# A change to a kernel

A Trainium2 kernel in Tile for eight cores. Each change is traced through the code before it is run; then its result is given, and at the end why.

## The inputs

The reference program's inputs, by name, type and shape, before any split over the cores:

~~~text
x: bfloat16 [32, 512, 64]
adj: bfloat16 [512, 512]
L0_gnn_weight_self: bfloat16 [64, 64]
L0_gnn_weight_neighbor: bfloat16 [64, 64]
L0_gnn_bias: bfloat16 [64]
L1_gnn_net_params: bfloat16 [8192]
L2_gnn_W: bfloat16 [64, 64]
L2_gnn_a: bfloat16 [128]
L3_gnn_Wh: bfloat16 [8, 64, 128]
L3_gnn_bh: bfloat16 [8, 128]
L3_gnn_W_out: bfloat16 [1024, 64]
L3_gnn_b_out: bfloat16 [64]
~~~

## The kernel

This version passes the check below.

~~~python
from concourse import mybir, bass
from concourse.masks import make_identity
F32 = mybir.dt.float32
BF = mybir.dt.bfloat16
F16 = mybir.dt.float16
AF = mybir.ActivationFunctionType
ALU = mybir.AluOpType
AX = mybir.AxisListType
P = 128
T = 4
N = 512
F = 64
H = 8
D = 128
NB = 4
BIG2 = -9000000000000000.0
BIG3 = -1e16
def input_shard_spec():
    return {"x": (("core_a", "core_b", "hbm"), None, None)}
def kernel(tc, ins, outs):
    nc = tc.nc
    V, S, G, PE = nc.vector, nc.scalar, nc.gpsimd, nc.tensor
    out = outs[0]
    with (
        tc.sbuf_pool(name="const", bufs=1) as cp,
        tc.sbuf_pool(name="state", bufs=1) as sp,
        tc.sbuf_pool(name="work", bufs=2) as wp,
        tc.sbuf_pool(name="small", bufs=4) as mp,
        tc.psum_pool(name="ps_s", bufs=5) as ps_s,
        tc.psum_pool(name="ps_a", bufs=2) as ps_a,
        tc.psum_pool(name="ps_o", bufs=1) as ps_o,
    ):
        S.preload_act_table_set("natural_log_exp_and_others")
        adjn = wp.tile([P, T, N], BF, name="pts", bufs=4)
        nc.sync.dma_start(out=adjn[:], in_=ins["adj"][:, :].rearrange("(p t) m -> p t m", t=T))
        xin = cp.tile([P, NB, T, F], BF, name="xin")
        nc.gpsimd.dma_start(out=xin[:], in_=ins["x"][:, :, :].rearrange("b (p t) f -> p b t f", t=T))
        idf = cp.tile([P, P], F32, name="idf")
        make_identity(nc, idf[:])
        idb = cp.tile([P, P], BF, name="idb")
        G.tensor_copy(idb[:], idf[:])
        idh = cp.tile([P, P], F16, name="idh")
        G.tensor_copy(idh[:], idf[:])
        bWs = cp.tile([P, 2, F], BF, name="bWs")
        bWn = cp.tile([P, 2, F], BF, name="bWn")
        bW1 = cp.tile([P, 2, 2, F], BF, name="bW1")
        V.memset(bWs[:], 0.0)
        V.memset(bWn[:], 0.0)
        V.memset(bW1[:], 0.0)
        npv = ins["L1_gnn_net_params"][:].rearrange("(l f g) -> f l g", l=2, f=F)
        WhP = cp.tile([P, H // 2, D], BF, name="WhP")
        WhZ = cp.tile([P, H // 2, 2, D], BF, name="WhZ")
        G.memset(WhZ[:], 0.0)
        wv = ins["L3_gnn_Wh"][:, :, :].rearrange("(i two) c d -> two c i d", two=2)
        b0 = cp.tile([1, 2, F], BF, name="b0")
        b0v = ins["L0_gnn_bias"][:].rearrange("(o f) -> o f", o=1)
        for h in range(2):
            sl = slice(h * F, (h + 1) * F)
            nc.sync.dma_start(out=bWs[sl, h, :], in_=ins["L0_gnn_weight_self"][:, :])
            nc.sync.dma_start(out=bWn[sl, h, :], in_=ins["L0_gnn_weight_neighbor"][:, :])
            nc.sync.dma_start(out=b0[:, h, :], in_=b0v)
        for h in range(2):
            nc.sync.dma_start(out=bW1[h * F:(h + 1) * F, :, h, :], in_=npv)
        W2 = cp.tile([F, F], BF, name="W2")
        nc.sync.dma_start(out=W2[:], in_=ins["L2_gnn_W"][:, :])
        a2 = cp.tile([F, 2], BF, name="a2")
        with nc.allow_non_contiguous_dma("small"):
            nc.sync.dma_start(out=a2[:], in_=ins["L2_gnn_a"][:].rearrange("(k f) -> f k", k=2))
        for h in range(2):
            nc.sync.dma_start(out=WhP[h * F:(h + 1) * F, :, :], in_=wv[h])
            nc.sync.dma_start(out=WhZ[h * F:(h + 1) * F, :, h, :], in_=wv[h])
        bhn = cp.tile([H, D], BF, name="bhn")
        nc.sync.dma_start(out=bhn[:], in_=ins["L3_gnn_bh"][:, :])
        Wout = cp.tile([P, H, F], BF, name="Wout")
        nc.sync.dma_start(out=Wout[:], in_=ins["L3_gnn_W_out"][:, :].rearrange("(h d) f -> d h f", h=H))
        bout = cp.tile([P, F], BF, name="bout")
        nc.sync.dma_start(out=bout[:], in_=ins["L3_gnn_b_out"][:].rearrange("(o f) -> o f", o=1).to_broadcast([P, F]))
        ones = cp.tile([1, P], BF, name="ones")
        V.memset(ones[:], 1.0)
        eps = cp.tile([P, 1], F32, name="eps")
        V.memset(eps[:], 1e-5)
        adjv = adjn[:].rearrange("p t (q j) -> p t j q", j=T)
        adjT = cp.tile([P, T, N], BF, name="adjT")
        for j in range(T):
            pt = ps_s.tile([P, 2 * N], BF, name="pq")
            for t in range(T):
                PE.transpose(pt[:, t * P:(t + 1) * P], adjv[:, t, j, :], idb[:])
            S.copy(adjT[:, j, :], pt[:, 0:N])
        adjp = cp.tile([P, T, N], BF, name="adjp")
        mask3 = wp.tile([P, T, N], F16, name="p", bufs=3)
        mask3b = cp.tile([P, T, N], BF, name="mask3b")
        adjm = cp.tile([P, T, N], BF, name="adjm")
        mb2 = cp.tile([P, T, N], BF, name="mb2")
        nid = cp.tile([P, P], BF, name="nid")
        W2T = cp.tile([P, 2, F], BF, name="W2T")
        wa1 = cp.tile([P, 2, N], F16, name="wa1")
        wa2 = cp.tile([P, 2, P], F16, name="wa2")
        bhT = cp.tile([P, H], F32, name="bhT")
        crow = cp.tile([1, F], BF, name="crow")
        M = cp.tile([P, H // 2, F], BF, name="M")
        A = cp.tile([P, H // 2, P], BF, name="A")
        G.memset(A[:], 0.0)
        rhs = [[cp.tile([P, 8, N], F16, name="rhs%d%d" % (k, e)) for e in range(2)] for k in range(2)]
        Z = [[cp.tile([P, N], BF, name="z%d%d" % (k, e)) for e in range(2)] for k in range(2)]
        for t in range(T):
            G.tensor_copy(adjp[:, t, :].rearrange("p (j q) -> p j q", j=T), adjv[:, t])
        G.tensor_scalar(mask3[:], adjp[:], 0.0, None, ALU.is_equal)
        G.tensor_scalar(mb2[:], adjp[:], 0.0, BIG2, ALU.is_le, ALU.mult)
        def setup_l2():
            G.memset(W2T[:], 0.0)
            G.memset(wa1[:], 0.0)
            W2d = wp.tile([F, 2, F], BF, name="W2d", bufs=1)
            G.tensor_copy(W2d[:], W2[:].unsqueeze(1).to_broadcast([F, 2, F]))
            pt = ps_s.tile([P, 2 * N], BF, name="pq")
            PE.transpose(pt[:, 0:F], W2d[:].rearrange("o k f -> o (k f)"), idb[0:F, 0:F])
            S.copy(W2T[0:F, 0, :], pt[0:F, 0:F])
            S.copy(W2T[F:P, 1, :], pt[F:P, 0:F])
            pa = ps_s.tile([P, N], F32, name="pq")
            PE.matmul(pa[:, 0:2], W2d[:].rearrange("o k f -> o (k f)"), a2[:], start=True, stop=True)
            wac = mp.tile([P, 2], F32, name="wac", bufs=1)
            S.copy(wac[:], pa[:, 0:2])
            G.memset(wa2[:], 0.0)
            for b in range(2):
                sl = slice(b * F, (b + 1) * F)
                G.tensor_copy(wa2[sl, b, :], wac[sl, 1:2].to_broadcast([F, P]))
                G.tensor_copy(wa1[sl, b, :], wac[sl, 0:1].to_broadcast([F, N]))
        def setup_l3():
            V.tensor_scalar(nid[:], idf[:], BIG3, None, ALU.mult)
            for k in range(2):
                for e in range(2):
                    dst = slice(F, P) if e == 0 else slice(0, F)
                    rv = rhs[k][e][dst, :, :].rearrange("p (t o) n -> p t o n", o=2)
                    for o in range(2):
                        nc.sync.dma_start(out=rv[:, :, o, :], in_=mask3[o * F:(o + 1) * F, :, :])
                    lo = F if e == 0 else 0
                    V.tensor_copy(Z[k][e][dst, :].rearrange("p (k n) -> p k n", n=F),
                                  nid[dst, lo:lo + F].unsqueeze(1).to_broadcast([F, 8, F]))
            G.tensor_copy(mask3b[:], mask3[:])
            G.tensor_tensor(adjm[:], adjp[:], mask3b[:], ALU.add)
            pt = ps_s.tile([P, 2 * N], BF, name="pq")
            PE.transpose(pt[:, 0:H], bhn[:], idb[0:H, 0:H])
            bhb = mp.tile([P, H], BF, name="bhb", bufs=1)
            V.tensor_copy(bhb[:], pt[:, 0:H])
            V.tensor_scalar(bhT[:], pt[:, 0:H], 0.99, None, ALU.mult)
            pa = ps_s.tile([P, N], F32, name="pq")
            for h in range(H):
                PE.matmul(pa[0:1, 0:F], bhb[:, h:h + 1], Wout[:, h, :], start=(h == 0), stop=(h == H - 1))
            V.tensor_scalar(crow[:], pa[0:1, 0:F], 0.01, None, ALU.mult)
            pt = ps_s.tile([P, 2 * N], BF, name="pq")
            for i in range(H // 2):
                PE.transpose(pt[:, i * P:(i + 1) * P], WhP[:, i, :], idb[:])
            wt = wp.tile([P, N], BF, name="wt", bufs=1)
            V.tensor_copy(wt[:], pt[:, 0:N])
            pa = ps_s.tile([P, N], F32, name="pq")
            pm = ps_s.tile([P, N], F32, name="pq")
            for h in range(H):
                w = wt[:, h * F:(h + 1) * F]
                PE.matmul(pa[0:F, h * F:(h + 1) * F], w, w, start=True, stop=True)
                PE.matmul(pm[(h % 2) * F:(h % 2 + 1) * F, (h // 2) * F:(h // 2 + 1) * F], w, Wout[:, h, :], start=True, stop=True)
            V.tensor_copy(A[0:F].rearrange("c i d -> c (i d)"), pa[0:F, :])
            V.tensor_scalar(M[:].rearrange("p i f -> p (i f)"), pm[:, 0:H // 2 * F], 0.01, None, ALU.mult)
        def layernorm(xv, hv, nb):
            for _ in ln_steps(xv, hv, nb):
                pass
        def ln_steps(xv, hv, nb):
            g = nb * T
            st = mp.tile([P, g, 6], F32, name="ln_s")
            mv = mp.tile([P, nb, T, 2], F32, name="ln_m")
            for b in range(nb):
                for t in range(T):
                    V.bn_stats(st[:, b * T + t, :], xv[:, b, t, :])
            for b in range(nb):
                for t in range(T):
                    V.bn_aggr(mv[:, b, t, :], st[:, b * T + t, :])
            yield
            lv = mp.tile([P, g], F32, name="ln_l")
            S.activation(lv[:].rearrange("p (b t) -> p b t", t=T), mv[:, :, :, 1], AF.Ln, bias=eps[:])
            r = mp.tile([P, g], F32, name="ln_r")
            S.activation(r[:], lv[:], AF.Exp, scale=-0.5)
            c = wp.tile([P, g, F], F32, name="ln_c")
            (V if nb > 1 else G).tensor_tensor(c[:].rearrange("p (b t) f -> p b t f", t=T), xv,
                            mv[:, :, :, 0:1].to_broadcast([P, nb, T, F]), ALU.subtract)
            yield
            for b in range(nb):
                V.scalar_tensor_tensor(hv[:, b], c[:, b * T:(b + 1) * T, :], 0.0,
                                       r[:, b * T:(b + 1) * T].unsqueeze(2).to_broadcast([P, T, F]), ALU.max, ALU.mult)
            yield
        def transpose_pair(src, dst, idn, dt):
            pt = ps_a.tile([P, 2 * N], dt, name="pa")
            for t in range(T):
                PE.transpose(pt[:, t * P:(t + 1) * P], src[:, t, :], idn[:])
            S.copy(dst[:], pt[:, 0:N])
        def normalise(u, dst):
            V.tensor_tensor(dst, u.po[:, :, 0:F], u.r[:].unsqueeze(2).to_broadcast([P, T, F]), ALU.mult)
        def adj_mul(h):
            pa = ps_a.tile([P, N], F32, name="pa")
            for j in range(T):
                PE.matmul(pa[:], h[:, j, :], adjT[:, j, :], start=(j == 0), stop=(j == T - 1))
            return pa
        def prologue(k):
            xv = xin[:, 2 * k:2 * k + 2]
            yield
            h = wp.tile([P, T, 2, F], F16, name="h")
            layernorm(xv, h[:].rearrange("p t b f -> p b t f"), 2)
            h2d = h[:].rearrange("p t b f -> p t (b f)")
            hT = wp.tile([P, N], F16, name="hT")
            transpose_pair(h2d, hT, idh, F16)
            pa = adj_mul(h2d)
            ts = wp.tile([P, N], F16, name="ts")
            S.copy(ts[:], pa[:])
            po = ps_s.tile([P, T, 2, F], F32, name="pq")
            for t in range(T):
                o = po[:, t].rearrange("p b f -> p (b f)")
                PE.matmul(o, hT[:, t * P:(t + 1) * P], bWs[:].rearrange("p b f -> p (b f)"), start=True, stop=False)
                PE.matmul(o, ts[:, t * P:(t + 1) * P], bWn[:].rearrange("p b f -> p (b f)"), start=False, stop=False)
                PE.matmul(o, ones[:], b0[:].rearrange("p b f -> p (b f)"), start=False, stop=True)
            x1 = sp.tile([P, 2, T, F], F32, name="x1_%d" % k)
            V.tensor_tensor(x1[:], xv, po[:].rearrange("p t b f -> p b t f"), ALU.add)
            yield
            h = wp.tile([P, T, 2, F], F16, name="h")
            layernorm(x1[:], h[:].rearrange("p t b f -> p b t f"), 2)
            pa = adj_mul(h[:].rearrange("p t b f -> p t (b f)"))
            ts = wp.tile([P, N], F16, name="ts")
            S.copy(ts[:], pa[:])
            po = ps_s.tile([P, T, 2, F], F32, name="pq")
            for t in range(T):
                PE.matmul(po[:, t].rearrange("p b f -> p (b f)"), ts[:, t * P:(t + 1) * P],
                          bW1[:, 0].rearrange("p b f -> p (b f)"), start=True, stop=True)
            yield
            z = wp.tile([P, T, P], BF, name="z")
            S.activation(z[:], po[:].rearrange("p t b f -> p t (b f)"), AF.Relu)
            pa = adj_mul(z)
            tz = wp.tile([P, N], BF, name="tz")
            S.copy(tz[:], pa[:])
            po = ps_s.tile([P, T, 2, F], F32, name="pq")
            for t in range(T):
                PE.matmul(po[:, t].rearrange("p b f -> p (b f)"), tz[:, t * P:(t + 1) * P],
                          bW1[:, 1].rearrange("p b f -> p (b f)"), start=True, stop=True)
            x2 = sp.tile([P, 2, T, F], F32, name="x2_%d" % k)
            for b in range(2):
                V.scalar_tensor_tensor(x2[:, b], po[:, :, b, :], 0.0, x1[:, b], ALU.max, ALU.add)
            yield
            h = wp.tile([P, T, 2, F], F16, name="h")
            layernorm(x2[:], h[:].rearrange("p t b f -> p b t f"), 2)
            hT = wp.tile([P, N], F16, name="hT")
            transpose_pair(h[:].rearrange("p t b f -> p t (b f)"), hT, idh, F16)
            po = ps_s.tile([P, T, 2, F], F32, name="pq")
            for t in range(T):
                PE.matmul(po[:, t].rearrange("p b f -> p (b f)"), hT[:, t * P:(t + 1) * P],
                          W2T[:].rearrange("p b f -> p (b f)"), start=True, stop=True)
            wh = wp.tile([P, 2, T, F + 1], F16, name="wh")
            G.memset(wh[:, :, :, F:F + 1], 1.0)
            S.copy(wh[:, :, :, 0:F].rearrange("p b t f -> p t b f"), po[:])
            x3 = sp.tile([P, 2, T, F], F32, name="x3_%d" % k)
            st[k] = (x2, hT, wh, x3)
            yield
        tasks = {}
        def add(slot, fn, prio=3):
            tasks.setdefault(slot, []).append((prio, fn))
        taken = set()
        used = set()
        def free(g):
            while g in used:
                g += 1
            used.add(g)
            return g
        def add_back(u, g, rv, done):
            while taken & {g, g + 1, g + 2, g + 3}:
                g += 1
            taken.update((g, g + 1, g + 2, g + 3))
            def av(ts):
                if 0 in ts:
                    u.po = ps_o.tile([P, T, F + 1], F32, name="po")
                for t in ts:
                    for j in range(T):
                        PE.matmul(u.po[:, t, :], u.pts[:, t * T + j, :], rv()[:, j, :], start=(j == 0), stop=(j == T - 1))
            add(g, lambda: av((0, 1)))
            add(g + 1, lambda: av((2, 3)))
            def rec():
                u.r = mp.tile([P, T], F32, name="rec")
                V.reciprocal(u.r[:], u.po[:, :, F])
            add(g + 3, rec, 0)
            add(g + 3, done, 2)
            return g
        def add_transpose(u, g, dma, lag=8):
            if dma:
                def go():
                    u.pts = wp.tile([P, T * T, P], F16, name="pts", bufs=4)
                    nc.sync.dma_start_transpose(out=u.pts[:], in_=u.p[:].rearrange("p t m -> p (t m)"))
                add(g, go, 2)
                return g + lag
            def half(v):
                if v == 0:
                    u.pts = wp.tile([P, T * T, P], F16, name="pts", bufs=4)
                pt = ps_s.tile([P, 2 * N], F16, name="pq")
                for c in range(8):
                    t, j = 2 * v + c // T, c % T
                    PE.transpose(pt[:, c * P:(c + 1) * P], u.p[:, t, j * P:(j + 1) * P], idh[:])
                dv = u.pts[:, 8 * v:8 * v + 8, :].rearrange("p c n -> p (c n)")
                if v:
                    S.copy(dv, pt[:])
                else:
                    V.tensor_copy(dv, pt[:])
            add(g, lambda: half(0))
            add(g + 2, lambda: half(1))
            return g + 3
        class Obj:
            pass
        def soft(u, t):
            if t == 0:
                u.p = wp.tile([P, T, N], F16, name="p", bufs=3)
            pq = u.pq[t]
            mx = mp.tile([P, 1], F32, name="mx", bufs=8)
            V.tensor_tensor_reduce(pq[:], pq[:], adjm[:, t, :], 1.0, -3.0e38, ALU.mult, ALU.max, mx[:])
            nm = mp.tile([P, 1], F32, name="nm", bufs=8)
            G.tensor_scalar(nm[:], mx[:], -1.0, None, ALU.mult)
            S.activation(u.p[:, t, :], pq[:], AF.Exp, bias=nm[:])
        LEAD = 2
        def l2_unit(b, g, dma):
            u = Obj()
            x2, hT, wh, x3 = st[b // 2]
            x2, x3, wh = x2[:, b % 2], x3[:, b % 2], wh[:, b % 2]
            def scores(t):
                if t == 0:
                    u.pq = {}
                    u.lg = [wp.tile([P, N], F32, name="lg", bufs=6) for t in range(T)]
                    u.mx = mp.tile([P, T], F32, name="mx2")
                pq = u.pq[t] = ps_s.tile([P, N], F32, name="pq")
                PE.matmul(pq[:], hT[:, t * P:(t + 1) * P], wa1[:, b % 2, :], start=True, stop=False)
                PE.matmul(pq[:], wa2[:, b % 2, :], hT[:], start=False, stop=True)
            def top(t):
                V.tensor_tensor_reduce(u.lg[t][:], u.pq[t][:], mb2[:, t, :], 1.0, -3.0e38, ALU.add, ALU.max, u.mx[:, t:t + 1])
            def leaky(t):
                if t:
                    V.scalar_tensor_tensor(u.lg[t][:], u.lg[t][:], 0.2, u.lg[t][:], ALU.mult, ALU.max)
                else:
                    lo = wp.tile([P, N], F32, name="lo", bufs=1)
                    G.tensor_scalar(lo[:], u.lg[t][:], 0.0, 4.0, ALU.max, ALU.mult)
                    G.tensor_tensor(lo[:], lo[:], u.lg[t][:], ALU.add)
                    G.tensor_scalar(u.lg[t][:], lo[:], 0.2, None, ALU.mult)
            def mid():
                m2 = mp.tile([P, T], F32, name="m2")
                V.scalar_tensor_tensor(m2[:], u.mx[:], 0.2, u.mx[:], ALU.mult, ALU.max)
                u.nm = mp.tile([P, T], F32, name="m1")
                V.tensor_scalar(u.nm[:], m2[:], -1.0, None, ALU.mult)
                u.p = wp.tile([P, T, N], F16, name="p", bufs=3)
            def ex(t):
                S.activation(u.p[:, t, :], u.lg[t][:], AF.Exp, bias=u.nm[:, t:t + 1])
            def done():
                u.hp = wp.tile([P, T, F], F32, name="hp")
                normalise(u, u.hp[:])
                u.mn = wp.tile([P, T, F], F32, name="mn")
                V.tensor_scalar(u.mn[:], u.hp[:], 0.0, None, ALU.min)
            def done2():
                S.activation(u.mn[:], u.mn[:], AF.Exp)
                V.scalar_tensor_tensor(x3, u.hp[:], 0.0, x2, ALU.max, ALU.add)
            def done3():
                V.scalar_tensor_tensor(x3, u.mn[:], -1.0, x3, ALU.add, ALU.add)
            for t in range(T):
                add(g + t - LEAD, lambda t=t: scores(t), 0)
                add(g + t, lambda t=t: top(t), 1)
                add(g + t, lambda t=t: leaky(t), 2)
                add(g + T + t, lambda t=t: ex(t), 1)
            add(g + T - 1, mid, 2)
            gb = add_back(u, add_transpose(u, g + 2 * T - 1, dma, 6), lambda: wh, done)
            add(gb + 4, done2)
            add(gb + 6, done3)
            return gb + 7
        Bs = {}
        def l3_start(bi, g):
            B = Bs[bi] = Obj()
            B.x3 = st[bi // 2][3][:, bi % 2]
            B.R = rhs[bi % 2]
            def s0():
                B.h = wp.tile([P, T, F + 1], F16, name="h3", bufs=3)
                G.memset(B.h[:, :, F:F + 1], 1.0)
                B.ln = ln_steps(B.x3.unsqueeze(1), B.h[:, :, 0:F].unsqueeze(1), 1)
                next(B.ln)
            def s0b():
                next(B.ln)
            def s0c():
                next(B.ln)
                B.hh = wp.tile([P, T, 2, F], F16, name="hh")
                G.tensor_copy(B.hh[:], B.h[:, :, 0:F].unsqueeze(2).to_broadcast([P, T, 2, F]))
            def s1():
                B.hT = wp.tile([P, N], F16, name="hT3")
                transpose_pair(B.hh[:].rearrange("p t b f -> p t (b f)"), B.hT, idh, F16)
                for e in range(2):
                    sl = slice(e * F, (e + 1) * F)
                    nc.sync.dma_start(out=B.R[e][sl, :, :], in_=B.hT[sl, :].unsqueeze(1).to_broadcast([F, 8, N]))
                B.cat = wp.tile([P, H, N], BF, name="cat")
                B.oT = [wp.tile([P, N], F16, name="oT", bufs=8) for i in range(H // 2)]
                B.on = {}
            add(g, s0)
            add(g + 1, s0b)
            add(g + 3, s0c)
            B.ready = free(g + 5)
            add(B.ready, s1)
        def l3_q(bi, i, g):
            B = Bs[bi]
            def go():
                pa = ps_a.tile([P, N], F32, name="pa")
                PE.matmul(pa[:], A[:, i, :], B.hT[:], start=True, stop=True)
                B.zs = wp.tile([P, N], BF, name="zs")
                S.copy(B.zs[:], pa[:])
            def put(e, c):
                sl, cl = slice(e * F, (e + 1) * F), slice(c * N // 2, (c + 1) * N // 2)
                G.tensor_copy(Z[i % 2][e][sl, cl], B.zs[sl, cl])
            lim = max(g - 6, B.ready + 1)
            while g in used:
                g -= 1
            assert g >= lim
            used.add(g)
            add(g, go)
            for k in range(4):
                add(g + 2 + k, lambda k=k: put(k // 2, k % 2), 2)
        def head_unit(bi, hd, g, dma):
            B = Bs[bi]
            u = Obj()
            u.pq = {}
            i, e = hd // 2, hd % 2
            def scores(t):
                zz = Z[i % 2][e]
                pq = u.pq[t] = ps_s.tile([P, N], F32, name="pq")
                for o in range(2):
                    blk = 2 * t + o
                    PE.matmul(pq[o * F:(o + 1) * F, :], zz[:, blk * F:(blk + 1) * F], B.R[e][:, blk, :], start=True, stop=True)
            def done():
                if e == 0:
                    B.on[i] = wp.tile([P, T, 2, F], F16, name="on")
                normalise(u, B.on[i][:, :, e, :])
            def ot():
                u.pt = ps_a.tile([P, 2 * N], F16, name="pa")
                for t in range(T):
                    PE.transpose(u.pt[:, t * P:(t + 1) * P], B.on[i][:, t].rearrange("p b f -> p (b f)"), idh[:])
            def ot2():
                S.copy(B.oT[i][:], u.pt[:, 0:N])
            def wh(k):
                pa = ps_a.tile([P, N], F32, name="pa")
                PE.matmul(pa[:], WhZ[:, i, k, :], B.oT[i][:], start=True, stop=True)
                S.activation(B.cat[:, 2 * i + k, :], pa[:], AF.Relu, bias=bhT[:, 2 * i + k:2 * i + k + 1], scale=0.99)
            if e == 0:
                l3_q(bi, i, g - 7)
            for t in range(T):
                add(g + t - t % 2 - LEAD, lambda t=t: scores(t), 0)
                add(g + t, lambda t=t: soft(u, t), 1)
            gb = add_transpose(u, g + T - 1, dma)
            gb = add_back(u, gb, lambda: B.h, done)
            if e == 1:
                gb = free(gb + 5)
                add(gb, ot)
                add(gb + 1, ot2, 2)
                for k in range(2):
                    gb = free(gb + 3 - 2 * k)
                    add(gb, lambda k=k: wh(k))
            return gb + 1
        def out_pre(bi, g):
            B = Bs[bi]
            B.ph = {}
            def h2(v):
                ph = B.ph[v] = ps_a.tile([P, 2, F], F32, name="pa")
                for t in range(2):
                    tl = slice((2 * v + t) * P, (2 * v + t + 1) * P)
                    PE.matmul(ph[:, t, :], ones[:], crow[:], start=True, stop=False)
                    for i in range(H // 2):
                        PE.matmul(ph[:, t, :], B.oT[i][:, tl], M[:, i, :], start=False, stop=False)
                    for hd in range(H):
                        PE.matmul(ph[:, t, :], B.cat[:, hd, tl], Wout[:, hd, :], start=False, stop=(hd == H - 1))
            def split(v):
                if v == 0:
                    B.hl = wp.tile([P, T, 2, 2, F], BF, name="hl", bufs=1)
                    B.hv = wp.tile([P, T, F + 1], BF, name="hv")
                    G.memset(B.hv[:, :, F:F + 1], 1.0)
                    B.t = {}
                hl, tv = B.hl, slice(2 * v, 2 * v + 2)
                S.copy(hl[:, tv, 0, 0, :], B.ph[v][:])
                V.tensor_tensor(hl[:, tv, 1, 0, :], B.ph[v][:], hl[:, tv, 0, 0, :], ALU.subtract)
                G.tensor_copy(hl[:, tv, :, 1, :], hl[:, tv, :, 0, :])
                G.tensor_tensor(B.hv[:, tv, 0:F], hl[:, tv, 0, 0, :], bout[:].unsqueeze(1).to_broadcast([P, 2, F]), ALU.add)
            def tr(k):
                x = B.t[k] = wp.tile([P, N], BF, name="t%d" % k, bufs=1)
                pt = ps_a.tile([P, 2 * N], BF, name="pa")
                for t in range(T):
                    off = (1, 0, 2)[k] * F
                    PE.transpose(pt[:, t * P:(t + 1) * P], B.hl[:, t].rearrange("p k o f -> p (k o f)")[:, off:off + P], idb[:])
                B.pt = pt
            def tr2(k):
                (V.tensor_copy if k == 1 else S.copy)(B.t[k][:], B.pt[:, 0:N])
            for v in range(2):
                g = free(g)
                add(g, lambda v=v: h2(v))
                add(g + 2, lambda v=v: split(v), 2)
                g += 1 + v
            for k in range(3):
                g = free(g + (k == 0))
                add(g, lambda k=k: tr(k))
                g += 1
                add(g, lambda k=k: tr2(k), 2)
            return g + 1
        def out_unit(bi, g, dma, ob):
            B = Bs[bi]
            u = Obj()
            u.pq = {}
            def scores(t):
                pq = u.pq[t] = ps_s.tile([P, N], F32, name="pq")
                tl = slice(t * P, (t + 1) * P)
                PE.matmul(pq[:], nid[:], mask3b[:, t, :], start=True, stop=False)
                PE.matmul(pq[:], B.t[0][:, tl], B.t[1][:], start=False, stop=False)
                PE.matmul(pq[:], B.t[0][:, tl], B.t[2][:], start=False, stop=True)
            def done():
                y = wp.tile([P, T, F], F32, name="y", bufs=1)
                normalise(u, y[:])
                yl = wp.tile([P, T, F], F32, name="yl", bufs=1)
                E = G if dma else V
                add(gb + 4, lambda: V.scalar_tensor_tensor(yl[:], y[:], 0.01, y[:], ALU.mult, ALU.max))
                add(gb + 5, lambda: E.tensor_tensor(ob.rearrange("p (t f) -> p t f", t=T), yl[:], B.x3, ALU.add))
            for t in range(T):
                add(g + t - t % 2 - LEAD, lambda t=t: scores(t), 0)
                add(g + t, lambda t=t: soft(u, t), 1)
            gb = add_transpose(u, g + T - 1, dma)
            gb = add_back(u, gb, lambda: B.hv, done)
            return gb + 3
        st = {}
        pros = [prologue(0), prologue(1)]
        for stage in range(5):
            for pr in pros:
                next(pr)
            if stage == 1:
                setup_l2()
            if stage == 2:
                setup_l3()
        obs = [sp.tile([P, NB - 1, T * F], BF, name="ob0"), sp.tile([P, 1, T * F], BF, name="ob1")]
        evs = [sp.tile([P, 8, NB - 1, T * F], BF, name="ev0"), sp.tile([P, 8, 1, T * F], BF, name="ev1")]
        ov = out[:, :, :].rearrange("(r b) (p t) f -> p r b (t f)", b=NB, t=T)
        g = LEAD
        x3_ready = {}
        for b in range(NB):
            x3_ready[b] = l2_unit(b, g, True)
            g += T
        l3_start(0, x3_ready[0])
        g = x3_ready[0] + 14
        ready = {}
        for b in range(NB):
            dma = b < NB - 1
            for hd in range(H):
                if b > 0 and ready.get(b - 1, g) <= g - LEAD:
                    del ready[b - 1]
                    out_unit(b - 1, g, True, obs[0][:, b - 1, :])
                    g += T
                if hd == 3 and b < NB - 1:
                    l3_start(b + 1, g)
                last = head_unit(b, hd, g, dma)
                g += T
            ready[b] = out_pre(b, last)
        assert list(ready) == [NB - 1]
        g = ready[NB - 1] + LEAD
        out_unit(NB - 1, g, False, obs[1][:, 0, :])
        ET = mybir.EngineType
        with tc.manual_schedule(engines={ET.PE, ET.DVE, ET.Activation, ET.Pool}):
            slot = 0
            while slot <= max(tasks):
                for _, fn in sorted(tasks.get(slot, ()), key=lambda z: z[0]):
                    fn()
                slot += 1
        for k, (b0_, nb) in enumerate(((0, NB - 1), (NB - 1, 1))):
            ev = evs[k]
            with tc.collective(replica_groups=[list(range(8))], shared_outs=[ev[:]], sems=1) as cc:
                (recv,) = cc.sems
                cc.remote_dma_broadcast_einops(ev[:].rearrange("p r b f -> p r (b f)"), obs[k][:].rearrange("p b f -> p (b f)"),
                                               remote_sem=recv, repeat="R p f -> S p R f")
                cc.wait_inc(recv, 16, acquire=[ev[:]])
            for b in range(nb):
                nc.sync.dma_start(out=ov[:, :, b0_ + b, :], in_=ev[:, :, b, :])
~~~

## The check

Each version is built for the chip and then run in the instruction-level simulator with its race detector on. The run must end, and the outputs must be finite and agree with the reference within bounds. A version can fail by a data race, a semaphore race, a deadlock, NaN or inf, wrong values, a read of memory that it has not written, or a refusal by the build. The simulator fills memory that was never written with NaN and refuses most reads of bytes that still belong to an earlier tile. Tile gives a tile its slot at its first write; tiles of one tag take their slots in the order in which the code first writes them, while other ready work may be reordered; a deadlock over slots is found when the kernel is built.

## Change 1, to the kernel above

~~~diff
--- before.py
+++ after.py
@@ -264,22 +264,25 @@
                 g += 1
             used.add(g)
             return g
-        def add_back(u, g, rv, done):
+        def window(g):
             while taken & {g, g + 1, g + 2, g + 3}:
                 g += 1
             taken.update((g, g + 1, g + 2, g + 3))
+            return g
+        def add_back(u, g, rv, done):
+            g = window(g)
             def av(ts):
                 if 0 in ts:
                     u.po = ps_o.tile([P, T, F + 1], F32, name="po")
                 for t in ts:
                     for j in range(T):
                         PE.matmul(u.po[:, t, :], u.pts[:, t * T + j, :], rv()[:, j, :], start=(j == 0), stop=(j == T - 1))
-            add(g, lambda: av((0, 1)))
-            add(g + 1, lambda: av((2, 3)))
+            add(g, lambda: av((0, 1)), 0)
+            add(g + 1, lambda: av((2, 3)), 0)
             def rec():
                 u.r = mp.tile([P, T], F32, name="rec")
                 V.reciprocal(u.r[:], u.po[:, :, F])
-            add(g + 3, rec, 0)
+            add(g + 3, rec, -2)
             add(g + 3, done, 2)
             return g
         def add_transpose(u, g, dma, lag=8):
@@ -310,11 +313,12 @@
             if t == 0:
                 u.p = wp.tile([P, T, N], F16, name="p", bufs=3)
             pq = u.pq[t]
+            sc = wp.tile([P, N], F32, name="lg", bufs=6) if t % 2 else pq
             mx = mp.tile([P, 1], F32, name="mx", bufs=8)
-            V.tensor_tensor_reduce(pq[:], pq[:], adjm[:, t, :], 1.0, -3.0e38, ALU.mult, ALU.max, mx[:])
+            V.tensor_tensor_reduce(sc[:], pq[:], adjm[:, t, :], 1.0, -3.0e38, ALU.mult, ALU.max, mx[:])
             nm = mp.tile([P, 1], F32, name="nm", bufs=8)
             G.tensor_scalar(nm[:], mx[:], -1.0, None, ALU.mult)
-            S.activation(u.p[:, t, :], pq[:], AF.Exp, bias=nm[:])
+            S.activation(u.p[:, t, :], sc[:], AF.Exp, bias=nm[:])
         LEAD = 2
         def l2_unit(b, g, dma):
             u = Obj()
@@ -331,13 +335,8 @@
             def top(t):
                 V.tensor_tensor_reduce(u.lg[t][:], u.pq[t][:], mb2[:, t, :], 1.0, -3.0e38, ALU.add, ALU.max, u.mx[:, t:t + 1])
             def leaky(t):
-                if t:
+                if t % 2:
                     V.scalar_tensor_tensor(u.lg[t][:], u.lg[t][:], 0.2, u.lg[t][:], ALU.mult, ALU.max)
-                else:
-                    lo = wp.tile([P, N], F32, name="lo", bufs=1)
-                    G.tensor_scalar(lo[:], u.lg[t][:], 0.0, 4.0, ALU.max, ALU.mult)
-                    G.tensor_tensor(lo[:], lo[:], u.lg[t][:], ALU.add)
-                    G.tensor_scalar(u.lg[t][:], lo[:], 0.2, None, ALU.mult)
             def mid():
                 m2 = mp.tile([P, T], F32, name="m2")
                 V.scalar_tensor_tensor(m2[:], u.mx[:], 0.2, u.mx[:], ALU.mult, ALU.max)
@@ -346,6 +345,10 @@
                 u.p = wp.tile([P, T, N], F16, name="p", bufs=3)
             def ex(t):
                 S.activation(u.p[:, t, :], u.lg[t][:], AF.Exp, bias=u.nm[:, t:t + 1])
+                if t % 2 == 0:
+                    p2 = wp.tile([P, N], F16, name="p2", bufs=1)
+                    S.activation(p2[:], u.lg[t][:], AF.Exp, bias=u.nm[:, t:t + 1], scale=0.2)
+                    V.tensor_tensor(u.p[:, t, :], u.p[:, t, :], p2[:], ALU.max)
             def done():
                 u.hp = wp.tile([P, T, F], F32, name="hp")
                 normalise(u, u.hp[:])
@@ -357,15 +360,15 @@
             def done3():
                 V.scalar_tensor_tensor(x3, u.mn[:], -1.0, x3, ALU.add, ALU.add)
             for t in range(T):
-                add(g + t - LEAD, lambda t=t: scores(t), 0)
+                add(g + t - LEAD, lambda t=t: scores(t), 1)
                 add(g + t, lambda t=t: top(t), 1)
                 add(g + t, lambda t=t: leaky(t), 2)
                 add(g + T + t, lambda t=t: ex(t), 1)
             add(g + T - 1, mid, 2)
-            gb = add_back(u, add_transpose(u, g + 2 * T - 1, dma, 6), lambda: wh, done)
+            gb = add_back(u, add_transpose(u, g + 2 * T - 1, dma, 5), lambda: wh, done)
             add(gb + 4, done2)
-            add(gb + 6, done3)
-            return gb + 7
+            add(gb + 5, done3)
+            return gb + 6
         Bs = {}
         def l3_start(bi, g):
             B = Bs[bi] = Obj()
@@ -413,7 +416,7 @@
             used.add(g)
             add(g, go)
             for k in range(4):
-                add(g + 2 + k, lambda k=k: put(k // 2, k % 2), 2)
+                add(g + 2 + k // 2, lambda k=k: put(k // 2, k % 2), 2)
         def head_unit(bi, hd, g, dma):
             B = Bs[bi]
             u = Obj()
@@ -434,49 +437,49 @@
                 for t in range(T):
                     PE.transpose(u.pt[:, t * P:(t + 1) * P], B.on[i][:, t].rearrange("p b f -> p (b f)"), idh[:])
             def ot2():
-                S.copy(B.oT[i][:], u.pt[:, 0:N])
+                V.tensor_copy(B.oT[i][:], u.pt[:, 0:N])
             def wh(k):
                 pa = ps_a.tile([P, N], F32, name="pa")
                 PE.matmul(pa[:], WhZ[:, i, k, :], B.oT[i][:], start=True, stop=True)
                 S.activation(B.cat[:, 2 * i + k, :], pa[:], AF.Relu, bias=bhT[:, 2 * i + k:2 * i + k + 1], scale=0.99)
             if e == 0:
-                l3_q(bi, i, g - 7)
-            for t in range(T):
-                add(g + t - t % 2 - LEAD, lambda t=t: scores(t), 0)
+                l3_q(bi, i, g - 6)
+            for t in range(T):
+                add(g + t - t % 2 - LEAD, lambda t=t: scores(t), 1)
                 add(g + t, lambda t=t: soft(u, t), 1)
             gb = add_transpose(u, g + T - 1, dma)
             gb = add_back(u, gb, lambda: B.h, done)
             if e == 1:
                 gb = free(gb + 5)
                 add(gb, ot)
-                add(gb + 1, ot2, 2)
+                add(gb + 2, ot2, -1)
                 for k in range(2):
                     gb = free(gb + 3 - 2 * k)
                     add(gb, lambda k=k: wh(k))
             return gb + 1
         def out_pre(bi, g):
             B = Bs[bi]
-            B.ph = {}
             def h2(v):
-                ph = B.ph[v] = ps_a.tile([P, 2, F], F32, name="pa")
-                for t in range(2):
-                    tl = slice((2 * v + t) * P, (2 * v + t + 1) * P)
-                    PE.matmul(ph[:, t, :], ones[:], crow[:], start=True, stop=False)
+                if v == 0:
+                    B.ph = ps_o.tile([P, T, F + 1], F32, name="po")
+                for t in (2 * v, 2 * v + 1):
+                    tl, ph = slice(t * P, (t + 1) * P), B.ph[:, t, 0:F]
+                    PE.matmul(ph, ones[:], crow[:], start=True, stop=False)
                     for i in range(H // 2):
-                        PE.matmul(ph[:, t, :], B.oT[i][:, tl], M[:, i, :], start=False, stop=False)
+                        PE.matmul(ph, B.oT[i][:, tl], M[:, i, :], start=False, stop=False)
                     for hd in range(H):
-                        PE.matmul(ph[:, t, :], B.cat[:, hd, tl], Wout[:, hd, :], start=False, stop=(hd == H - 1))
-            def split(v):
-                if v == 0:
-                    B.hl = wp.tile([P, T, 2, 2, F], BF, name="hl", bufs=1)
-                    B.hv = wp.tile([P, T, F + 1], BF, name="hv")
-                    G.memset(B.hv[:, :, F:F + 1], 1.0)
-                    B.t = {}
-                hl, tv = B.hl, slice(2 * v, 2 * v + 2)
-                S.copy(hl[:, tv, 0, 0, :], B.ph[v][:])
-                V.tensor_tensor(hl[:, tv, 1, 0, :], B.ph[v][:], hl[:, tv, 0, 0, :], ALU.subtract)
-                G.tensor_copy(hl[:, tv, :, 1, :], hl[:, tv, :, 0, :])
-                G.tensor_tensor(B.hv[:, tv, 0:F], hl[:, tv, 0, 0, :], bout[:].unsqueeze(1).to_broadcast([P, 2, F]), ALU.add)
+                        PE.matmul(ph, B.cat[:, hd, tl], Wout[:, hd, :], start=False, stop=(hd == H - 1))
+            def hi():
+                B.hl = wp.tile([P, T, 2, 2, F], BF, name="hl", bufs=1)
+                S.copy(B.hl[:, :, 0, 0, :], B.ph[:, :, 0:F])
+            def lo():
+                hl = B.hl
+                B.hv = wp.tile([P, T, F + 1], BF, name="hv")
+                G.memset(B.hv[:, :, F:F + 1], 1.0)
+                V.tensor_tensor(hl[:, :, 1, 0, :], B.ph[:, :, 0:F], hl[:, :, 0, 0, :], ALU.subtract)
+                G.tensor_copy(hl[:, :, :, 1, :], hl[:, :, :, 0, :])
+                G.tensor_tensor(B.hv[:, :, 0:F], hl[:, :, 0, 0, :], bout[:].unsqueeze(1).to_broadcast([P, T, F]), ALU.add)
+                B.t = {}
             def tr(k):
                 x = B.t[k] = wp.tile([P, N], BF, name="t%d" % k, bufs=1)
                 pt = ps_a.tile([P, 2 * N], BF, name="pa")
@@ -486,11 +489,12 @@
                 B.pt = pt
             def tr2(k):
                 (V.tensor_copy if k == 1 else S.copy)(B.t[k][:], B.pt[:, 0:N])
-            for v in range(2):
-                g = free(g)
-                add(g, lambda v=v: h2(v))
-                add(g + 2, lambda v=v: split(v), 2)
-                g += 1 + v
+            g = window(g)
+            add(g, lambda: h2(0), 0)
+            add(g + 1, lambda: h2(1), 0)
+            add(g + 2, hi, 2)
+            add(g + 3, lo, 2)
+            g += 4
             for k in range(3):
                 g = free(g + (k == 0))
                 add(g, lambda k=k: tr(k))
@@ -515,7 +519,7 @@
                 add(gb + 4, lambda: V.scalar_tensor_tensor(yl[:], y[:], 0.01, y[:], ALU.mult, ALU.max))
                 add(gb + 5, lambda: E.tensor_tensor(ob.rearrange("p (t f) -> p t f", t=T), yl[:], B.x3, ALU.add))
             for t in range(T):
-                add(g + t - t % 2 - LEAD, lambda t=t: scores(t), 0)
+                add(g + t - t % 2 - LEAD, lambda t=t: scores(t), 1)
                 add(g + t, lambda t=t: soft(u, t), 1)
             gb = add_transpose(u, g + T - 1, dma)
             gb = add_back(u, gb, lambda: B.hv, done)
@@ -538,21 +542,24 @@
             x3_ready[b] = l2_unit(b, g, True)
             g += T
         l3_start(0, x3_ready[0])
-        g = x3_ready[0] + 14
+        g = x3_ready[0] + 12
         ready = {}
         for b in range(NB):
             dma = b < NB - 1
             for hd in range(H):
-                if b > 0 and ready.get(b - 1, g) <= g - LEAD:
-                    del ready[b - 1]
-                    out_unit(b - 1, g, True, obs[0][:, b - 1, :])
+                for o in [o for o in ready if ready[o] <= g - LEAD]:
+                    del ready[o]
+                    out_unit(o, g, True, obs[0][:, o, :])
                     g += T
                 if hd == 3 and b < NB - 1:
                     l3_start(b + 1, g)
                 last = head_unit(b, hd, g, dma)
                 g += T
-            ready[b] = out_pre(b, last)
-        assert list(ready) == [NB - 1]
+            if b == NB - 1 and ready:
+                (o,) = ready
+                g = max(g, ready.pop(o) + LEAD)
+                out_unit(o, g, True, obs[0][:, o, :])
+            ready[b] = out_pre(b, last); print("READY", b, g, last, ready)
         g = ready[NB - 1] + LEAD
         out_unit(NB - 1, g, False, obs[1][:, 0, :])
         ET = mybir.EngineType
~~~

### Trace

1. Hunks in order.
 - `window(g)` is split out of `add_back`. Same `taken` set, 4 slots per window.
 - `av` moves to priority 0 and `rec` to priority -2. They touch `po` (ps_o, bufs=1, one bank).
 - `soft`: odd `t` writes to a `wp` tile of tag `lg` (bufs=6) instead of in place in `pq`.
 - `leaky`/`ex`: even `t` keeps raw logits. A second Exp goes to `p2` (bufs=1), followed by a V max into `u.p`. The `lo` tile is gone.
 - `scores` priority goes 0 to 1. The L2 lag goes 6 to 5 and `done3` moves to gb+5, so `l2_unit` returns gb+6.
 - `put`: two per slot. `ot2` moves to V at gb+2, priority -1. `l3_q` starts from g-6.
 - `out_pre`: `h2` now accumulates in a `po` tile instead of two `pa` tiles, and reserves a `window`. `hi`/`lo` replace `split`.
 - Driver: start is +12, a loop over ready batches, an extra `out_unit` for a leftover batch, and a `print`.

2. Even-row Exp. exp(max(x, 0.2x) + nm) equals max(exp(x+nm), exp(0.2x+nm)). The Trainium skill gives ACTIVATE as func(scale*in+bias), so `scale=0.2, bias=u.nm` is the second term. With nm = -max(mx, 0.2mx), neither term has a positive exponent beyond rounding for a row with an edge. V reads two SBUF tiles starting at partition 0. `ex(3)` is at slot g+7, priority 1; the transposing DMA is at g+7, priority 2. The `V.tensor_tensor` for t=2 is already at g+6. The values hold.

3. Does `lg` collide between `soft` and L2? L2 units run at g=2, 6, 10, 14; the last `ex` is at 14+4+3=21. The first head is at g=32. In L2, tile 6 (unit 1, t=2, slot 8) reuses tile 0, read last by unit 0's `ex(0)` at slot 6. No conflict.

4. `out_pre` in `po`: `B.ph` is [P,4,65] F32, 1040 bytes, within a 2 KiB bank. Each region opens with `start=True` and closes before the next t. The skill says a first matmul clears bits, not data, over the bank; completed columns keep their data. Readers `hi` (g+2) and `lo` (g+3) lie inside the reserved window, so no other `po` writer comes between them in code order. The values are sound.

5. The new reservation consumes slots, however. Heads advance by T=4 and each takes a 4-slot window, as does each `out_unit`. The sequence has no spare capacity, so does every `out_pre` window delay all later `av` work for good? The slots are run by hand next.

6. L2: unit 0 has `add_transpose` at 9, plus 5 gives 14. Windows are 14, 18, 22, 26. `x3_ready[0]` is 20, so the first head is at g=32. Batch 0 heads at 32..60 take windows g+11: 43, 47, ..., 71. Head 7: `ot` at free(76)=76, `wh` at 79 and 80, returning 81. `out_pre(0,81)` takes 81..84 and returns 90 after `tr` at 86, 87, 88.

7. Batch 1: head 0 (g=64) takes 75..78. Head 1 (g=68) wants 79, which overlaps 81, and gets 85. The lateness is 6. Heads 2..6 (g=72..88) get 89, 93, 97, 101, 105. At hd 7, g=92, `ready[0]`=90 <= 90 holds, so `out_unit(0)` gets 109; head 7 (g=96) gets 113. `ot` is at 118, `wh` at 121 and 122, returning 123. `out_pre(1,123)` takes 123..126 and returns 132.

8. Batch 2: head 0 (g=100) gets 117..120. Head 1 (g=104) would get 121 but overlaps 123, and gets 127. The lateness is 12. Heads 2..7 (g=108..128) get 131, 135, 139, 143, 147, 151. No `out_unit` is inserted: 132 <= g-2 fails even at g=128. In this batch the transposes are DMAs on the SP queue, which is not in the manual set. Head 7's DMA (slot 131) merely waits for head 3's `av` at 136. The three `p` buffers tolerate it, since the `p` tile that reuses head 7's is first written at slot 140.

9. Batch 3: `dma` is False. Head 0 has g=132 (132 <= 130 fails, so no `out_unit` precedes it). `add(g, lambda: half(0))` sits at slot 135, and `V.tensor_copy(dv, pt[:])` there is the first write of its `pts` tile. Tag `pts` has bufs=4. The preceding four tiles belong to batch 2 heads 4, 5, 6, 7, so the slot needed is head 4's. Head 4's readers are `av((0,1))` at 139 and `av((2,3))` at 140.

10. Can PE reach slot 140 while V stands at slot 135? `av` at 139 makes the first write of head 4's `po` tile, and ps_o has bufs=1. The previous holder is head 3, window 135..138. Its `rec` and `done`, which read `u.po` on V, are both at slot 138. V's order is fixed inside `tc.manual_schedule(engines={ET.PE, ET.DVE, ...})`, so slot 138 work on V follows the slot 135 copy. The skill also calls the VectorE queue strict FIFO.

11. The cycle: V copy at 135 waits for release of head 4's `pts`, i.e. PE `av` at 139/140. That `av` waits for `po`, released by V `done` at 138. That `done` stands behind the V copy at 135. Priority changes do not help, as they reorder only within one slot.

12. Is the count right for the passing code? There `out_pre` took no window and `po` was not its tile. With no 12-slot lateness, head k-4's `av` ended at g-4, before `half(0)` at g+3. The cycle arises from the added reservation.

13. Remaining places. `l3_q` assertions: batch 2 head 0 wants 94; 94 and 93 are used, so it takes 92, with limit 88. Head 2 wants 102 and takes 100. Batch 3 head 0 takes 126, limit 126. These hold. `ready[1]`=132 is consumed at g=136, leaving only batch 2 for `(o,) = ready`. `print` has no device effect.

14. Weighing: arithmetic, PSUM groups and operands hold. The only fault found is the slot cycle among `pts` and `po` on V and PE, fixed by the code's order rather than by timing. The forecast is a deadlock over tile slots, expected when the kernel is built, before any value is compared.

Verdict before the run: it deadlocks (chance of passing: 4 in 100).

### Result

The version deadlocked.

~~~text
concourse.bass_interp.DeadlockException: Deadlock detected!
Tile pts_2778 (needed by I-2788, InstTensorCopy from kernel.py::306) is waiting for a slot of tag 'pts' (without tag= or offset=, a tile's tag is its name) of pool 'work' (bufs=4); all of that tag's slots are held by pts_2467, pts_2544, pts_2627, pts_2709.
Tile pq_2820 (needed by I-2821, InstMatmult from kernel.py::301) is waiting for a slot of tag 'pq' (without tag= or offset=, a tile's tag is its name) of pool 'ps_s' (bufs=5); all of that tag's slots are held by pq_2750, pq_2754, pq_2779, pq_2803, pq_2807.
If the tiles on a line above must be live at the same time, raise bufs= for their tag or give some of them another tag.
Core 0, ins I-2799, InstCustomDveAnt from kernel.py::318 deadlocked waiting for instruction I-2788, InstTensorCopy from kernel.py::306 to start in instruction I-2799
Core 0, ins I-2801, InstTensorScalarPtr from kernel.py::320 deadlocked waiting for instruction I-2799, InstCustomDveAnt from kernel.py::318 to complete in instruction I-2801
Core 0, ins I-2802, InstActivation from kernel.py::321 deadlocked waiting for instruction I-2799, InstCustomDveAnt from kernel.py::318 to complete in instruction I-2802
Core 0, ins I-2802, InstActivation from kernel.py::321 deadlocked waiting for instruction I-2801, InstTensorScalarPtr from kernel.py::320 to complete in instruction I-2802
Core 0, ins I-2813, InstActivation from kernel.py::444 deadlocked waiting for instruction I-2802, InstActivation from kernel.py::321 to start in instruction I-2813
Core 0, ins I-2816, InstCustomDveAnt from kernel.py::318 deadlocked waiting for instruction I-2799, InstCustomDveAnt from kernel.py::318 to start in instruction I-2816
Core 0, ins I-2818, InstTensorScalarPtr from kernel.py::320 deadlocked waiting for instruction I-2816, InstCustomDveAnt from kernel.py::318 to complete in instruction I-2818
[cut]
~~~

## Trying a fix

Steps 9 to 11 found it: pts_2778 is batch 3 head 0's tile, I-2788 its `V.tensor_copy(dv, pt[:])`; the four holders are heads 4 to 7 of batch 2. The pq_2820 line shows where PE stops, before head 4's `av`: it is a leg of the cycle, not only a consequence. Batch 3 must start each unit only after the fourth-last unit's `av` slots.

~~~diff
--- before.py
+++ after.py
@@ -260,4 +260,5 @@
         taken = set()
         used = set()
+        backs = []
         def free(g):
             while g in used:
@@ -272,4 +273,5 @@
         def add_back(u, g, rv, done):
             g = window(g)
+            backs.append(g)
             def av(ts):
                 if 0 in ts:
@@ -548,4 +550,6 @@
             dma = b < NB - 1
             for hd in range(H):
+                if not dma:
+                    g = max(g, backs[-4] - 1)
                 for o in [o for o in ready if ready[o] <= g - LEAD]:
                     del ready[o]
~~~

Batch 3 now opens at 138 with `out_unit(1)`; its heads start at 142, 146, 150, 154, 164, 168, 176 and 180, with `out_unit(2)` at 172. Every `half(0)` follows the needed `av` pair by at least one slot. The `l3_q` slots become 134, 142, 158 and 170, within their limits. No buffer grows. The remaining risk is a fault beyond slot 135, which the deadlock hid, or a miscounted slot. Chance of passing: 85 in 100.

The patched version passed the check.

The run confirms that the start bound removes the cycle for the check; the patched version was not run on a chip. "must start each unit only after" overstates: `backs[-4] - 1` lets a unit start one slot before that `av`; it is the copy of its transposes, three slots after its start, that this bound puts after the pair. Batch 3's heads start later, and `out_unit(2)` now runs before heads 6 and 7. Batches 1 and 2 keep their lateness.

## Why change 1 failed

By the check's rule a tile takes its slot at its first write, and `tc.manual_schedule` fixes the order of each engine it lists. PE stops before head 4's `av`, at slot 137's second `half`: of the held `pq` tiles, `pq_2779` is read by the waiting copy itself and the other four by V work behind it. Before the change `out_pre` reserved no window, so each freeing `av` stood before the copy in the order.

On a chip. The build stops while the instructions are being ordered, so no program exists and nothing reaches a chip.

The trace in hindsight. Steps 7 to 9 decided it: the lateness of 6, then 12, and the `pts` copy at 135 set against `av` at 139 and 140 all recount correctly. Step 11 closes the cycle through `po` and `done` at 138. That wait is real in the code, but the message shows PE waiting for a `pq` slot, at the transposes of slot 137, a leg the trace did not name. Step 13 is false in "takes 126, limit 126": `lim = max(g - 6, B.ready + 1)` with g = 126 and `B.ready` = 117 gives 120, and the assertion still holds. The run showed no second fault. The patched version keeps the two-Exp form and `out_pre`'s use of `po`, which settles those doubts for the simulator.

To carry over. When a change adds a reservation to a timetable whose windows already fill the whole spacing, carry the lateness forward to the last units, and compare each tile's first write with the slot of the read that frees its buffer. Follow every tag the engines in between must obtain, since a cycle can close on more than one.
